# Rebalancing first-expert weight splitting in layer 0 and the score softmax in layer 1 attention across Pool, Vector and Scalar engines

A Trainium2 kernel in raw Bass, reviewed for correctness before it was run.

## The reference

~~~python
import numpy as np
import jax
import jax.numpy as jnp
def _softmax(x, axis=-1):
    return jax.nn.softmax(x, axis=axis)
def _gelu(x):
    return jax.nn.gelu(x, approximate=True)
def _silu(x):
    return jax.nn.silu(x)
def _sigmoid(x):
    return jax.nn.sigmoid(x)
def _layernorm(x, axis=-1, eps=1e-05):
    m = jnp.mean(x, axis=axis, keepdims=True)
    v = jnp.var(x, axis=axis, keepdims=True)
    return (x - m) / jnp.sqrt(v + eps)
def _scatter_add(tgt, idx, src, axis=0):
    return tgt.at[idx].add(src)
def _segment_sum(src, seg, n):
    return jax.ops.segment_sum(src, seg, n)
kernel_name = 'mk_flamingo_gated_d2_seqx_r8_b68cca'
def setup_inputs(seed: int=0):
    np.random.seed(seed)
    _w = jnp.asarray
    def _rec_inputs():
        import jax
        import jax.numpy as jnp
        _rk = jax.random.key(seed)
        x = -0.0002928 + 1 * jax.random.normal(jax.random.fold_in(_rk, 1), (8, 128, 128), jnp.float32)
        _lenS = 128 - jax.random.randint(jax.random.fold_in(_rk, 7), (8,), 0, max(1, 128 // 4) + 1, jnp.int32)
        _lenS2 = 77 - jax.random.randint(jax.random.fold_in(_rk, 8), (8,), 0, max(1, 77 // 4) + 1, jnp.int32)
        _ctx_768P = jax.random.normal(jax.random.fold_in(_rk, 11), (8, 16, 96), jnp.float32)
        _ctx_768c = jax.random.dirichlet(jax.random.fold_in(_rk, 511), 0.3 * jnp.ones((16,), jnp.float32), (8, 77))
        _ctx_768t = jnp.einsum('bsk,bkd->bsd', _ctx_768c, _ctx_768P)
        _ctx_768t = _ctx_768t * jax.lax.rsqrt(jnp.mean(jnp.square(_ctx_768t)) + 1e-12) * 0.953939
        ctx_768 = 2.09791e-05 + 1.00001 * (_ctx_768t + 0.3 * jax.random.normal(jax.random.fold_in(_rk, 611), (8, 77, 96), jnp.float32))
        _g = jax.random.normal(jax.random.fold_in(_rk, 9001), (2, 2), jnp.float32)
        _g = jnp.sign(_g) * jnp.maximum(jnp.abs(_g), 1.0) + (_g == 0) * 1.0
        g_xattn = _g[0]
        g_ffn = _g[1]
        return (x, ctx_768, g_xattn, g_ffn)
    x, ctx_768, g_xattn, g_ffn = _rec_inputs()
    def _L0_xattn_setup():
        import jax, jax.numpy as jnp
        import numpy as np
        HEADS = 8
        DIM_HEAD = 128
        ATTN_MATRIX_SCALE = 1.5
        SCALE = DIM_HEAD ** (-0.5)
        def _split_heads(t):
            b, n, _ = t.shape
            t = t.reshape(b, n, HEADS, DIM_HEAD)
            return t.transpose(2, 0, 1, 3).reshape(HEADS, b * n, DIM_HEAD)
        key = jax.random.key(seed)
        ks = jax.random.split(key, 7)
        b, n, m = (2, 256, 256)
        qd, cd, inner = (128, 96, HEADS * DIM_HEAD)
        x = jax.random.normal(ks[0], (b, n, qd), dtype=jnp.float32)
        context = jax.random.normal(ks[1], (b, m, cd), dtype=jnp.float32)
        Wq = jax.random.normal(ks[2], (qd, inner), dtype=jnp.float32) * qd ** (-0.5)
        Wk = jax.random.normal(ks[3], (cd, inner), dtype=jnp.float32) * cd ** (-0.5)
        Wv = jax.random.normal(ks[4], (cd, inner), dtype=jnp.float32) * cd ** (-0.5)
        Wout = jax.random.normal(ks[5], (inner, qd), dtype=jnp.float32) * inner ** (-0.5)
        bout = jnp.zeros((qd,), dtype=jnp.float32)
        return {'x': x, 'context': context, 'Wq': Wq, 'Wk': Wk, 'Wv': Wv, 'Wout': Wout, 'bout': bout}
    _L0_xattn_all = _L0_xattn_setup()
    _L0_xattn_in = {k: v for k, v in _L0_xattn_all.items() if k in ('Wq', 'Wk', 'Wv', 'Wout', 'bout')}
    del _L0_xattn_all
    def _L0_ffn_setup():
        import math
        import jax, jax.numpy as jnp
        import numpy as np
        TOP_K = 2
        CAP_FACTOR = 1.25
        CLAMP = 10000.0
        key = jax.random.key(seed)
        k1, k2, k3, k4, k5 = jax.random.split(key, 5)
        B, S, D, F, E = (4, 256, 128, 512, 8)
        std = 0.02
        return {'x': jax.random.normal(k1, (B, S, D), dtype=jnp.float32), 'Wr': jax.random.normal(k2, (D, E), dtype=jnp.float32) * std, 'W1': jax.random.normal(k3, (E, D, F), dtype=jnp.float32) * std, 'W3': jax.random.normal(k4, (E, D, F), dtype=jnp.float32) * std, 'W2': jax.random.normal(k5, (E, F, D), dtype=jnp.float32) * std}
    _L0_ffn_all = _L0_ffn_setup()
    _L0_ffn_in = {k: v for k, v in _L0_ffn_all.items() if k in ('Wr', 'W1', 'W3', 'W2')}
    del _L0_ffn_all
    def _L1_xattn_setup():
        import jax, jax.numpy as jnp
        import numpy as np
        HEADS = 16
        DIM_HEAD = 64
        SCALE = DIM_HEAD ** (-0.5)
        QUERY_DIM = 128
        CONTEXT_DIM = 96
        INNER_DIM = HEADS * DIM_HEAD
        key = jax.random.key(seed)
        ks = jax.random.split(key, 7)
        B, Nq, Nk = (8, 512, 77)
        x = jax.random.normal(ks[0], (B, Nq, QUERY_DIM), dtype=jnp.float32)
        context = jax.random.normal(ks[1], (B, Nk, CONTEXT_DIM), dtype=jnp.float32)
        Wq = jax.random.normal(ks[2], (QUERY_DIM, INNER_DIM), dtype=jnp.float32) * QUERY_DIM ** (-0.5)
        Wk = jax.random.normal(ks[3], (CONTEXT_DIM, INNER_DIM), dtype=jnp.float32) * CONTEXT_DIM ** (-0.5)
        Wv = jax.random.normal(ks[4], (CONTEXT_DIM, INNER_DIM), dtype=jnp.float32) * CONTEXT_DIM ** (-0.5)
        Wo = jax.random.normal(ks[5], (INNER_DIM, QUERY_DIM), dtype=jnp.float32) * INNER_DIM ** (-0.5)
        bo = jnp.zeros((QUERY_DIM,), dtype=jnp.float32)
        return {'x': x, 'context': context, 'Wq': Wq, 'Wk': Wk, 'Wv': Wv, 'Wo': Wo, 'bo': bo}
    _L1_xattn_all = _L1_xattn_setup()
    _L1_xattn_in = {k: v for k, v in _L1_xattn_all.items() if k in ('Wq', 'Wk', 'Wv', 'Wo', 'bo')}
    del _L1_xattn_all
    def _L1_ffn_setup():
        import jax, jax.numpy as jnp
        import numpy as np
        B, S, H = (2, 128, 128)
        E, F = (8, 512)
        GATE_TEMP = 0.1
        key = jax.random.key(seed)
        ks = jax.random.split(key, 6)
        s_h = 1.0 / np.sqrt(H)
        s_f = 1.0 / np.sqrt(F)
        return {'hidden_states': jax.random.normal(ks[0], (B, S, H), dtype=jnp.float32), 'w_router': jax.random.normal(ks[1], (H, E), dtype=jnp.float32) * s_h, 'w_gating': jax.random.normal(ks[2], (H, E), dtype=jnp.float32) * s_h, 'w_gate': jax.random.normal(ks[3], (E, H, F), dtype=jnp.float32) * s_h, 'w_up': jax.random.normal(ks[4], (E, H, F), dtype=jnp.float32) * s_h, 'w_down': jax.random.normal(ks[5], (E, F, H), dtype=jnp.float32) * s_f}
    _L1_ffn_all = _L1_ffn_setup()
    _L1_ffn_in = {k: v for k, v in _L1_ffn_all.items() if k in ('w_router', 'w_gating', 'w_gate', 'w_up', 'w_down')}
    del _L1_ffn_all
    return {'x': x, 'ctx_768': ctx_768, 'g_xattn': g_xattn, 'g_ffn': g_ffn, 'L0_xattn_Wq': _L0_xattn_in['Wq'], 'L0_xattn_Wk': _L0_xattn_in['Wk'], 'L0_xattn_Wv': _L0_xattn_in['Wv'], 'L0_xattn_Wout': _L0_xattn_in['Wout'], 'L0_xattn_bout': _L0_xattn_in['bout'], 'L0_ffn_Wr': _L0_ffn_in['Wr'], 'L0_ffn_W1': _L0_ffn_in['W1'], 'L0_ffn_W3': _L0_ffn_in['W3'], 'L0_ffn_W2': _L0_ffn_in['W2'], 'L1_xattn_Wq': _L1_xattn_in['Wq'], 'L1_xattn_Wk': _L1_xattn_in['Wk'], 'L1_xattn_Wv': _L1_xattn_in['Wv'], 'L1_xattn_Wo': _L1_xattn_in['Wo'], 'L1_xattn_bo': _L1_xattn_in['bo'], 'L1_ffn_w_router': _L1_ffn_in['w_router'], 'L1_ffn_w_gating': _L1_ffn_in['w_gating'], 'L1_ffn_w_gate': _L1_ffn_in['w_gate'], 'L1_ffn_w_up': _L1_ffn_in['w_up'], 'L1_ffn_w_down': _L1_ffn_in['w_down']}
def reference(x, ctx_768, g_xattn, g_ffn, L0_xattn_Wq, L0_xattn_Wk, L0_xattn_Wv, L0_xattn_Wout, L0_xattn_bout, L0_ffn_Wr, L0_ffn_W1, L0_ffn_W3, L0_ffn_W2, L1_xattn_Wq, L1_xattn_Wk, L1_xattn_Wv, L1_xattn_Wo, L1_xattn_bo, L1_ffn_w_router, L1_ffn_w_gating, L1_ffn_w_gate, L1_ffn_w_up, L1_ffn_w_down):
    import jax
    import jax.numpy as jnp
    def _L0_xattn_ref(x, context, Wq, Wk, Wv, Wout, bout):
        import jax, jax.numpy as jnp
        import numpy as np
        HEADS = 8
        DIM_HEAD = 128
        ATTN_MATRIX_SCALE = 1.5
        SCALE = DIM_HEAD ** (-0.5)
        def _split_heads(t):
            b, n, _ = t.shape
            t = t.reshape(b, n, HEADS, DIM_HEAD)
            return t.transpose(2, 0, 1, 3).reshape(HEADS, b * n, DIM_HEAD)
        b, n, _ = x.shape
        qh = _split_heads(jnp.einsum('bnq,qi->bni', x, Wq))
        kh = _split_heads(jnp.einsum('bmc,ci->bmi', context, Wk))
        vh = _split_heads(jnp.einsum('bmc,ci->bmi', context, Wv))
        sim = jnp.einsum('hid,hjd->hij', qh, kh) * SCALE
        mean = jnp.mean(sim, axis=-1, keepdims=True)
        sim = (sim - mean) * ATTN_MATRIX_SCALE + mean
        attn = jax.nn.softmax(sim, axis=-1)
        out = jnp.einsum('hij,hjd->hid', attn, vh)
        out = out.reshape(HEADS, b, n, DIM_HEAD).transpose(1, 2, 0, 3)
        out = out.reshape(b, n, HEADS * DIM_HEAD)
        return jnp.einsum('bni,iq->bnq', out, Wout) + bout
    def _L0_ffn_ref(x, Wr, W1, W3, W2):
        import math
        import jax, jax.numpy as jnp
        import numpy as np
        TOP_K = 2
        CAP_FACTOR = 1.25
        CLAMP = 10000.0
        B, S, D = x.shape
        E = Wr.shape[1]
        K = TOP_K
        T = B * S
        cap = max(1, math.ceil(T * K * CAP_FACTOR / E))
        xf = x.reshape(T, D)
        logits = jnp.clip(xf @ Wr, -CLAMP, CLAMP)
        top_v, top_i = jax.lax.top_k(logits, K)
        m = jnp.max(top_v, axis=-1, keepdims=True)
        expv = jnp.exp(top_v - m)
        top_p = expv / (jnp.sum(expv, axis=-1, keepdims=True) + 1e-12)
        Sp = T * K
        experts = top_i.reshape(Sp)
        weights = top_p.reshape(Sp)
        tokens = jnp.repeat(jnp.arange(T), K)
        oh = experts[:, None] == jnp.arange(E)[None, :]
        pos = jnp.sum(jnp.cumsum(oh.astype(jnp.int32), axis=0) * oh, axis=-1) - 1
        kept = pos < cap
        pos_safe = jnp.where(kept, pos, cap)
        xe = jnp.zeros((E, cap + 1, D), x.dtype).at[experts, pos_safe].set(xf[tokens])[:, :cap]
        h = jax.nn.silu(jnp.einsum('ecd,edf->ecf', xe, W1)) * jnp.einsum('ecd,edf->ecf', xe, W3)
        ye = jnp.einsum('ecf,efd->ecd', h, W2)
        yp = ye[experts, jnp.minimum(pos_safe, cap - 1)]
        wk = weights * kept.astype(weights.dtype)
        out = jnp.zeros((T, D), x.dtype).at[tokens].add(wk[:, None] * yp)
        return out.reshape(B, S, D)
    def _L1_xattn_ref(x, context, Wq, Wk, Wv, Wo, bo):
        import jax, jax.numpy as jnp
        import numpy as np
        HEADS = 16
        DIM_HEAD = 64
        SCALE = DIM_HEAD ** (-0.5)
        QUERY_DIM = 128
        CONTEXT_DIM = 96
        INNER_DIM = HEADS * DIM_HEAD
        B, Nq, _ = x.shape
        Nk = context.shape[1]
        q = x @ Wq
        k = context @ Wk
        v = context @ Wv
        q = q.reshape(B, Nq, HEADS, DIM_HEAD).transpose(0, 2, 1, 3)
        k = k.reshape(B, Nk, HEADS, DIM_HEAD).transpose(0, 2, 1, 3)
        v = v.reshape(B, Nk, HEADS, DIM_HEAD).transpose(0, 2, 1, 3)
        sim = jnp.einsum('bhid,bhjd->bhij', q, k) * SCALE
        attn = jax.nn.softmax(sim, axis=-1)
        out = jnp.einsum('bhij,bhjd->bhid', attn, v)
        out = out.transpose(0, 2, 1, 3).reshape(B, Nq, INNER_DIM)
        return out @ Wo + bo
    def _L1_ffn_ref(hidden_states, w_router, w_gating, w_gate, w_up, w_down):
        import jax, jax.numpy as jnp
        import numpy as np
        B, S, H = (2, 128, 128)
        E, F = (8, 512)
        GATE_TEMP = 0.1
        x = hidden_states
        router_probs = jax.nn.softmax(jnp.einsum('bsh,he->bse', x, w_router), axis=-1)
        gate_weights = jax.nn.softmax(jnp.einsum('bsh,he->bse', x, w_gating) / GATE_TEMP, axis=-1)
        g = jnp.einsum('bsh,ehf->ebsf', x, w_gate)
        u = jnp.einsum('bsh,ehf->ebsf', x, w_up)
        h = jax.nn.silu(g) * u
        expert_out = jnp.einsum('ebsf,efh->ebsh', h, w_down)
        cw = router_probs * gate_weights
        cw = cw / (jnp.sum(cw, axis=-1, keepdims=True) + 1e-09)
        out = jnp.einsum('ebsh,bse->bsh', expert_out, cw)
        return out
    x = x + jnp.tanh(g_xattn[0]) * _L0_xattn_ref(_layernorm(x, axis=-1), ctx_768, L0_xattn_Wq, L0_xattn_Wk, L0_xattn_Wv, L0_xattn_Wout, L0_xattn_bout)
    x = x + jnp.tanh(g_ffn[0]) * _L0_ffn_ref(_layernorm(x, axis=-1), L0_ffn_Wr, L0_ffn_W1, L0_ffn_W3, L0_ffn_W2)
    x = x + jnp.tanh(g_xattn[1]) * _L1_xattn_ref(_layernorm(x, axis=-1), ctx_768, L1_xattn_Wq, L1_xattn_Wk, L1_xattn_Wv, L1_xattn_Wo, L1_xattn_bo)
    x = x + jnp.tanh(g_ffn[1]) * _L1_ffn_ref(_layernorm(x, axis=-1), L1_ffn_w_router, L1_ffn_w_gating, L1_ffn_w_gate, L1_ffn_w_up, L1_ffn_w_down)
    return x
_drawn_inputs = setup_inputs
def setup_inputs(seed=0):
    import zlib
    import numpy as np
    out = dict(_drawn_inputs(seed))
    spreads = {'g_ffn': (-1.0, 0.556), 'L0_xattn_bout': (0.0, 0.1), 'L1_xattn_bo': (0.0, 0.295)}
    factors = {'L0_ffn_Wr': 8.0, 'L0_ffn_W1': 7.239, 'L0_ffn_W3': 7.282, 'L0_ffn_W2': 7.225}
    for name, (base, spread) in spreads.items():
        noise = np.random.default_rng([zlib.crc32(name.encode()), seed]).standard_normal(out[name].shape)
        drawn = base * np.exp(spread * noise) if base else spread * noise
        out[name] = jnp.asarray(drawn.astype(out[name].dtype))
    for name, factor in factors.items():
        out[name] = (out[name] * factor).astype(out[name].dtype)
    return out
~~~

## The kernel before

This version passed the check below.

Parts that the change does not touch are left out, as marked.

~~~python
from contextlib import ExitStack
import numpy as np
import concourse.bass as bass
from concourse import mybir
F32 = mybir.dt.float32
F32R = mybir.dt.float32r
BF16 = mybir.dt.bfloat16
U32 = mybir.dt.uint32
ALU = mybir.AluOpType
ACT = mybir.ActivationFunctionType
AX = mybir.AxisListType
P = 128
D = 128
C = 96
B, S, M = 8, 128, 77
T = B * S
TT = T // P
KEYS = B * M
KT = -(-KEYS // P)
KLAST = KEYS - (KT - 1) * P
H0, DH0 = 8, 128
H1, DH1 = 16, 64
E, F = 8, 512
FT = F // P
TOPK = 2
CAP = max(1, -(-T * TOPK * 5 // (4 * E)))
SLOTS = E * CAP
EPS = 1e-5
BANK = 512
# ... lines 30 to 44 left out
class Core:
# ... lines 46 to 49 left out
    def sb(self, name, shape, dt=F32):
        return self.stack.enter_context(self.nc.sbuf_tensor("sb_" + name, shape, dt))
    def split(self, name, shape):
        return Split(self.sb(name + "_hi", shape, F32R)[:], self.sb(name + "_lo", shape, F32R)[:])
    def sem(self, name):
        return self.stack.enter_context(self.nc.semaphore(name))
# ... lines 56 to 81 left out
def prepare0(core, g, io):
    nc = core.nc
    with ExitStack() as stack:
# ... lines 85 to 105 left out
        CTX, WQ, WK, WV, QK, VO, XN = range(7)
        K0 = 7
        V0 = K0 + H0
        JOBS = V0 + KT
# ... lines 110 to 173 left out
        def _(dve):
# ... lines 175 to 177 left out
            for j in range(JOBS):
# ... lines 179 to 181 left out
                if j == QK:
                    dve.wait_ge(wout_hi, 1)
                    dve.tensor_tensor(wout_s.lo, wout[:], f32(wout_s.hi), ALU.subtract).then_inc(wout_lo, 1)
                ps, to, factor = evacuation(j)
                dve.wait_ge(hi_done, j + 1)
                if factor == 1.0:
                    dve.tensor_tensor(to.lo, ps, f32(to.hi), ALU.subtract).then_inc(lo_done, 1)
                else:
                    dve.scalar_tensor_tensor(out=to.lo, in0=ps, scalar=factor, in1=f32(to.hi),
                                             op0=ALU.mult, op1=ALU.subtract).then_inc(lo_done, 1)
        @block.tensor
        def _(pe):
# ... lines 194 to 236 left out
def attention0(core, g, io):
    nc = core.nc
    with ExitStack() as stack:
# ... lines 240 to 251 left out
        UNITS = 2 * H0
        TURNS = TT // 2
        CHUNKS = [(0, 3), (3, KT)]
        DRAIN = 6
# ... lines 256 to 283 left out
        def _(pool):
            for i in range(4):
                pool.memset(weights[i][:, KEYS:KT * P], 0.0).then_inc(pad_done, 1)
            def step(turn, s):
                if s < 2 and not isinstance(turn, int):
                    wait(pool, scores_done, unit(turn, s - 1))
                    at = bass.ds((turn * 2 + s) * P, P)
                    pool.tensor_copy(queries[s].hi, f32(g.xnT.hi[:, at])).then_inc(queries_ready, 1)
                    pool.tensor_copy(queries[s].lo, f32(g.xnT.lo[:, at])).then_inc(queries_ready, 1)
                if exists(turn, s - 2):
                    u = s - 2
# ... lines 295 to 300 left out
        def _(pe):
# ... lines 302 to 309 left out
            def step(turn, s):
                if exists(turn, s):
# ... lines 312 to 314 left out
                    elif s < 2:
                        pe.wait_ge(queries_ready, turn * 4 + 2 * s - 2)
                    wait(pe, exp_done, unit(turn, s - 1))
                    for b in range(2):
                        last = matmul3(pe, scores(s)[:, b, :], q,
                                       g.keys0[:, s // 2, b * half:(b + 1) * half])
                    last.then_inc(scores_done, 1)
                if exists(turn, s - 2):
# ... lines 323 to 326 left out
                    for i, (a, b) in enumerate(CHUNKS):
                        wait(pe, lo_done, unit(turn, u - 1) * 2 + i + 1)
                        for kt in range(a, b):
                            last = pe.transpose(turned_bank(i)[:, (kt - a) * P:(kt - a + 1) * P],
                                                weights[u % 4][:, kt * P:(kt + 1) * P], g.ident[:])
                        last.then_inc(turned, 1)
                if s == 4 and exists(turn, s - 5):
                    pe.wait_ge(out_done, turn)
# ... lines 335 to 347 left out
        def _(act):
            def step(turn, s):
# ... lines 350 to 352 left out
                if exists(turn, s - 2):
# ... lines 354 to 356 left out
                    for i, (a, b) in enumerate(CHUNKS):
                        act.wait_ge(turned, unit(turn, u) * 2 + i + 1)
                        act.copy(weightsT[(u // 2) % 2].hi[:, a:b, u % 2, :],
                                 turned_bank(i)[:, 0:(b - a) * P].rearrange("p (k q) -> p k q", q=P)).then_inc(hi_done, 1)
                if exists(turn, s):
                    act.wait_ge(max_done, unit(turn, s + 1))
                    wait(act, turned, unit(turn, s - 3) * 2)
                    wait(act, recip_done, unit(turn, s - 3))
                    act.activation(weights[s % 4][:, 0:KEYS].rearrange("p (b n) -> p b n", b=2), scores(s),
                                   ACT.Exp, bias=neg_max[:, s % 2:s % 2 + 1],
                                   accum_out=den[:, s % 4:s % 4 + 1]).then_inc(exp_done, 1)
            steps(step, act)
        @block.vector
        def _(dve):
            def step(turn, s):
                if exists(turn, s):
                    dve.wait_ge(scores_done, unit(turn, s + 1))
                    wait(dve, exp_done, unit(turn, s - 1))
                    dve.tensor_reduce(neg_max[:, s % 2:s % 2 + 1], scores(s), AX.XY, ALU.max,
                                      negate=True).then_inc(max_done, 1)
                if exists(turn, s - 2):
                    u = s - 2
                    for i, (a, b) in enumerate(CHUNKS):
                        dve.wait_ge(hi_done, unit(turn, u) * 2 + i + 1)
                        dve.tensor_tensor(weightsT[(u // 2) % 2].lo[:, a:b, u % 2, :],
                                          turned_bank(i)[:, 0:(b - a) * P].rearrange("p (k q) -> p k q", q=P),
                                          f32(weightsT[(u // 2) % 2].hi[:, a:b, u % 2, :]),
                                          ALU.subtract).then_inc(lo_done, 1)
                if exists(turn, s):
                    wait(dve, norm_done, unit(turn, s - 3))
                    dve.wait_ge(exp_done, unit(turn, s + 1))
                    dve.reciprocal(rden[:, s % 4:s % 4 + 1], den[:, s % 4:s % 4 + 1]).then_inc(recip_done, 1)
                if s == 5 and exists(turn, s - 6):
                    dve.wait_ge(back_done, turn)
                    dve.tensor_tensor(g.attended[:, bass.ds((turn - 1) * 2 * D, 2 * D)].rearrange("p (t d) -> p t d", d=D),
                                      back_ps.rearrange("p (t d) -> p t d", d=D),
                                      g.bias0[:].unsqueeze(1).to_broadcast([P, 2, D]), ALU.add).then_inc(attended_done, 1)
            steps(step, dve)
LAYER0_EXPERTS = ("L0_ffn_W1", "L0_ffn_W3", "L0_ffn_W2")
LAYER1_EXPERTS = ("L1_ffn_w_gate", "L1_ffn_w_up", "L1_ffn_w_down")
def load_expert(sp, io, names, e, raw, loaded, which=(0, 1, 2)):
    for n in which:
        w = io[names[n]]
        if n < 2:
            src = w.rearrange("e d f -> (e d) f")[bass.ds(e * D, D), :]
            sp.dma_start(raw[n][:], src).then_inc(loaded, 16)
        else:
            src = w.rearrange("e f d -> (e f) d")[bass.ds(e * F, F), :]
            sp.dma_start(raw[n][:].rearrange("p (t d) -> p t d", d=D),
                         src.rearrange("(t p) d -> p t d", p=P)).then_inc(loaded, 16)
SLOT_TILES = [(0, 112), (112, 216), (216, CAP)]
NSLOT = len(SLOT_TILES)
CREDIT = 16
FIRST_SLOTS, LIKE_SLOTS = SLOT_TILES[0][1], SLOT_TILES[1][1] - SLOT_TILES[1][0]
# ... lines 411 to 417 left out
def dispatch(core, g, io):
    nc = core.nc
    with ExitStack() as stack:
# ... lines 421 to 451 left out
        WQ, WK, WV, QK, K = 0, 1, 2, 3, 4
        QK_B = K + H1 // 4
        VO = K + H1 + 1
        JOBS = VO + 2
        LATE = K + 4
        RING = 3
# ... lines 458 to 494 left out
        def _(pool):
# ... lines 496 to 505 left out
            pool.wait_ge(wo_hi, 1)
            pool.tensor_tensor(wo_s.lo, wo[:], f32(wo_s.hi), ALU.subtract).then_inc(wo_lo, 1)
            pool.wait_ge(g.expert_in_zeroed, 16 * E)
            pool.wait_ge(at_done, 1)
# ... lines 510 to 517 left out
        def _(act):
# ... lines 519 to 527 left out
            for d in range(2):
                act.wait_ge(turned, d + 1)
                act.copy(xnT[:, d * T // 2:(d + 1) * T // 2], turned_ps(d)).then_inc(turned_out, 1)
            for j in range(K, K + RING):
                evacuate(j)
            act.wait_ge(lead_done, 1)
            act.activation(second[:], lead[:], ACT.Exp).then_inc(second_done, 1)
            for j in range(K + RING, JOBS):
                evacuate(j)
        @block.vector
        def _(dve):
            step = Chain(dve, g.dve_steps)
            def evacuate(j):
                ps, to, factor = evacuation(j)
                dve.wait_ge(hi_done, j + 1)
                if factor == 1.0:
                    dve.tensor_tensor(to.lo, ps, f32(to.hi), ALU.subtract).then_inc(lo_done, 1)
                else:
                    for o in range(2):
# ... lines 547 to 562 left out
            for k in range(TOPK):
# ... lines 564 to 571 left out
                if k == 0:
                    step(dve.scalar_tensor_tensor(
                        out=masked[:].rearrange("p t e -> p (t e)"),
                        in0=chosen[:, 0].rearrange("p t e -> p (t e)"), scalar=-4e4,
                        in1=logits[:].rearrange("p t e -> p (t e)"), op0=ALU.mult, op1=ALU.add))
            dve.tensor_tensor(counted[:], chosen[:, 0], chosen[:, 1], ALU.add).then_inc(counted_done, 1)
            dve.tensor_tensor(lead[:], best[:, 1, :], best[:, 0, :], ALU.subtract).then_inc(lead_done, 1)
            step(dve.tensor_scalar(base[:], topped[:], float(-CAP), float(CAP * E), ALU.mult, ALU.add))
            evacuate(K)
# ... lines 581 to 606 left out
        def _(pe):
            def job(j):
# ... lines 609 to 631 left out
                else:
                    h = head(j)
                    pe.wait_ge(lo_done, (QK if h < H1 // 2 else QK_B) + 1)
                    for b in range(2):
                        last = matmul3(pe, ps[:, b, 0:half], qk[:, h // 8, h % 2, h % 8 // 2, :],
# ... lines 637 to 642 left out
            for t in range(TT):
# ... lines 644 to 646 left out
                if t % (TT // 2) == TT // 2 - 1:
                    last.then_inc(turned, 1)
            pe.wait_ge(loaded["wr"], 16)
            for t in range(TT):
# ... lines 651 to 665 left out
def experts0(core, g, io):
    nc = core.nc
    with ExitStack() as stack:
        c = core.scope(stack)
        TILES, NT, FIRST, LIKE = SLOT_TILES, NSLOT, FIRST_SLOTS, LIKE_SLOTS
# ... lines 671 to 704 left out
        def _(sp):
            def step(turn, i, ahead=True):
                e = turn * 2 + i
                if isinstance(turn, int) and turn == 0:
                    return
                sp.wait_ge(up_w_lo, e * 2 - 2)
                load_expert(sp, io, LAYER0_EXPERTS, e, raw[i], w_loaded[i], (0, 1))
                sp.wait_ge(turned, e - 1)
                move_slots(sp, g.expert_in, e, rows[i], r_loaded[i], False)
                sp.wait_ge(down_w_lo, e - 1)
                load_expert(sp, io, LAYER0_EXPERTS, e, raw[i], w2_loaded[i], (2,))
            turns(step, sp)
        @block.gpsimd
        def _(pool):
            def low(i, n):
                i = i % 2
                return pool.tensor_tensor(parts[i][n].lo, raw[i][n][:], f32(parts[i][n].hi), ALU.subtract)
            def up_low(turn, i, n):
                e = turn * 2 + i
                wait(pool, up_done, (e - 1) * FT)
                pool.wait_ge(up_w_hi, e * 2 + n + 1)
                low(i, n).then_inc(up_w_lo, 1)
            def step(turn, i, ahead=True):
                e = turn * 2 + i
                if ahead:
                    up_low(turn, i + 1, 0)
                wait(pool, down_done, e - 1)
                pool.wait_ge(down_w_hi, e + 1)
                low(i, 2).then_inc(down_w_lo, 1)
                if ahead:
                    up_low(turn, i + 1, 1)
            for n in range(2):
                up_low(0, 0, n)
            turns(step, pool)
        @block.scalar
        def _(act):
            def split_weight(turn, i, n):
                e = turn * 2 + i
                act.wait_ge((w_loaded, w2_loaded)[n == 2][i % 2], (turn + (i // 2)) * (16 if n == 2 else 32)
                            + (16 if n == 2 else 32))
                if n == 0:
                    wait(act, up_done, (e - 1) * FT)
                if n == 2:
                    wait(act, down_done, e - 1)
                act.copy(parts[i % 2][n].hi, raw[i % 2][n][:]).then_inc(down_w_hi if n == 2 else up_w_hi, 1)
            def tokens_hi(turn, i):
                act.wait_ge(turned, turn * 2 + i + 1)
                act.copy(tokensT[i % 2].hi, turned_ps).then_inc(turned_hi, 1)
            def hidden_high(turn, i, f):
                if before(turn, i):
                    return
                e = turn * 2 + i
                if f == 0:
                    wait(act, down_done, e - 1)
                act.wait_ge(mult_done, e * FT + f + 1)
                act.copy(hid[i % 2].hi[:, f, :], hidden[f % 2][:]).then_inc(hid_hi, 1)
            def store(turn, i):
# ... lines 762 to 764 left out
                move_slots(act, g.expert_out, turn * 2 + i, result[i % 2], stored[i % 2], True)
            def step(turn, i, ahead=True):
                e = turn * 2 + i
                for f in range(FT):
# ... lines 769 to 794 left out
        def _(dve):
            def tokens_lo(turn, i):
                dve.wait_ge(turned_hi, turn * 2 + i + 1)
                dve.tensor_tensor(tokensT[i % 2].lo, turned_ps, f32(tokensT[i % 2].hi),
                                  ALU.subtract).then_inc(turned_lo, 1)
            def copy_down(turn, i):
                if before(turn, i):
# ... lines 802 to 812 left out
            def hidden_low(turn, i, f):
                if before(turn, i):
                    return
                dve.wait_ge(hid_hi, (turn * 2 + i) * FT + f + 1)
                dve.tensor_tensor(hid[i % 2].lo[:, f, :], hidden[f % 2][:], f32(hid[i % 2].hi[:, f, :]),
                                  ALU.subtract).then_inc(hid_lo, 1)
            def step(turn, i, ahead=True):
                e = turn * 2 + i
                for f in range(FT):
                    n = e * FT + f
                    if f == 0:
                        copy_down(turn, i - 2)
                        hidden_low(turn, i - 1, FT - 1)
                    if f == 2:
                        copy_result(turn, i - 2)
                    if f == 3 and ahead:
                        tokens_lo(turn, i + 1)
                    dve.wait_ge(silu_done, n + 1)
                    wait(dve, hid_lo, n - 1)
                    dve.tensor_tensor(hidden[f % 2][:], silu[f % 2][:], up_bank(f, 1), ALU.mult).then_inc(mult_done, 1)
                    if f > 0:
                        hidden_low(turn, i, f - 1)
            for i in range(2):
                dve.sem_inc(stored[i], CREDIT)
            dve.sem_inc(down_copied, 1)
            tokens_lo(0, 0)
            turns(step, dve)
            hidden_low(E // 2, -1, FT - 1)
            for i in range(2):
                copy_down(E // 2, i - 2)
                copy_result(E // 2, i - 2)
        @block.tensor
        def _(pe):
            def transposes(turn, i):
                e = turn * 2 + i
                pe.wait_ge(r_loaded[i % 2], (turn + i // 2) * 32 + 32)
                wait(pe, turned_lo, e)
                wait(pe, up_done, (e - 1) * FT)
                for s, (a, b) in enumerate(TILES):
                    last = pe.transpose(turned_ps[:, a:b], rows[i % 2][0:b - a, s, :], g.ident[0:b - a, 0:b - a])
                last.then_inc(turned, 1)
            def down(turn, i, f):
                if before(turn, i):
                    return
                e = turn * 2 + i
                if f == 0:
                    pe.wait_ge(down_w_lo, e + 1)
                    wait(pe, down_copied, e)
                pe.wait_ge(hid_lo, e * FT + f + 1)
                last = matmul3(pe, down_ps(i), parts[i % 2][2][:, f * D:(f + 1) * D], hid[i % 2][:, f, :],
# ... lines 863 to 865 left out
            def back(turn, i):
# ... lines 867 to 873 left out
                last.then_inc(back_done, 1)
            def step(turn, i, ahead=True):
                e = turn * 2 + i
                pe.wait_ge(up_w_lo, e * 2 + 2)
                pe.wait_ge(turned_lo, e + 1)
                for f in range(FT):
# ... lines 880 to 896 left out
def combine(core, g, io):
    nc = core.nc
    with ExitStack() as stack:
# ... lines 900 to 912 left out
        JOBS = 2 * B
        RING = 3
# ... lines 915 to 957 left out
        def _(act):
# ... lines 959 to 962 left out
            for d in range(2):
                act.wait_ge(turned, d + 1)
                act.copy(g.xn1T.hi[:, half(d)], turned_ps(d)).then_inc(hi_done, 1)
        @block.vector
        def _(dve):
# ... lines 968 to 977 left out
            step(last)
            dve.tensor_scalar(var_eps[:], moments[:, :, 1], EPS, None, ALU.add).then_inc(var_done, 1)
            dve.wait_ge(rstd_done, 1)
            layernorm_apply(dve, g.x, moments, rstd, xn, xn_done)
# ... lines 982 to 985 left out
        def _(pe):
# ... lines 987 to 995 left out
            for t in range(TT):
                pe.wait_ge(xn_done, t + 1)
                d, at = t // (TT // 2), t % (TT // 2) * P
                last = pe.transpose(turned_ps(d)[:, at:at + P], xn[:, t, :], g.ident[:])
                if t % (TT // 2) == TT // 2 - 1:
                    last.then_inc(turned, 1)
N1 = H1 * M
NT1 = -(-N1 // P)
LAST1 = N1 - (NT1 - 1) * P
def load_values(sp, g, b, i):
    rows = g.values1.rearrange("b n d -> (b n) d")[bass.ds(b * N1, N1), :]
    sp.dma_start(g.raw_values[i][:, 0:NT1 - 1, :],
                 rows[0:(NT1 - 1) * P, :].rearrange("(t p) d -> p t d", p=P)).then_inc(g.values_loaded[i], 16)
    sp.dma_start(g.raw_values[i][0:LAST1, NT1 - 1, :], rows[(NT1 - 1) * P:N1, :]).then_inc(g.values_loaded[i], 16)
def attention1(core, g, io):
    nc = core.nc
    with ExitStack() as stack:
        c = core.scope(stack)
        NT, LAST = NT1, LAST1
        CHUNKS = [(0, 4), (4, 8), (8, NT)]
        xnT, raw_values, values_loaded = g.xn1T, g.raw_values, g.values_loaded
        pad_done = c.sem("e_pad")
        queries = [c.split(f"queries1_{i}", [D, P]) for i in range(2)]
        values = [c.split(f"values1_{i}", [P, NT, D]) for i in range(2)]
        maximum = c.sb("max1", [P, H1])
        den, rden = c.sb("den1", [P, H1]), c.sb("rden1", [P, H1])
        weights = [c.sb(f"weights1_{i}", [P, NT * P]) for i in range(2)]
        by_head = [w[:, 0:N1].rearrange("p (h k) -> p h k", k=M) for w in weights]
        weightsT = c.split("turned1", [P, NT * P])
        queries_ready, v_hi, v_lo = c.sem("e_q"), c.sem("e_vhi"), c.sem("e_vlo")
        scores_done, max_done, sub_done, exp_done = (c.sem("e_" + n) for n in ("scores", "max", "sub", "exp"))
        den_done, rden_done, norm_done = c.sem("e_den"), c.sem("e_rden"), c.sem("e_norm")
        turned, hi_done, lo_done = c.sem("e_turned"), c.sem("e_hi"), c.sem("e_lo")
        pv_done, x_done = c.sem("e_pv"), c.sem("e_x")
        GROUPS = [(0, 0, 6), (1, 6, 12), (2, 12, 16)]
        NC = len(CHUNKS)
        HEADS = [slice(0, 12), slice(12, 16)]
        def scores_views():
            yield g.psum[:, 0:2, 0:6 * M].rearrange("p b (h k) -> p b h k", k=M), slice(0, 12)
            yield g.psum[:, 2:3, 0:4 * M].rearrange("p b (h k) -> p b h k", k=M), slice(12, 16)
        def chunk(p):
            a, z = CHUNKS[p]
            return g.psum[:, 3 + p, 0:(z - a) * P]
        def output(i):
            return g.psum[:, 6 + i, 0:D]
        def turns(step, engine):
            for i in range(2):
                step(0, i, True, False)
            with engine.Fori(1, B // 2) as turn:
                for i in range(2):
                    step(turn, i, True, True)
            for i in range(2):
                step(B // 2, i, False, True)
        def middle(turn, i, new):
            return (new or i == 0) and not (isinstance(turn, int) and turn + i == 0)
        def b_parity(i):
            return (i - 1) % 2
        block = stack.enter_context(nc.Block())
        @block.sync
        def _(sp):
            def step(turn, i, new, old):
                if new and old:
                    b = turn * 2 + i
                    sp.wait_ge(v_lo, b - 1)
# ... lines 1060 to 1062 left out
        def _(pool):
            for i in range(2):
                pool.memset(weights[i][:, N1:NT * P], 0.0).then_inc(pad_done, 1)
            def step(turn, i, new, old):
                if not middle(turn, i, new):
                    return
                b = turn * 2 + i - 1
                j = b_parity(i)
                pool.wait_ge(rden_done, b + 1)
                pool.tensor_tensor(by_head[j], by_head[j], rden[:].unsqueeze(2).to_broadcast([P, H1, M]),
                                   ALU.mult).then_inc(norm_done, 1)
                pool.wait_ge(v_hi, b + 1)
                pool.tensor_tensor(values[j].lo, raw_values[j][:], f32(values[j].hi), ALU.subtract).then_inc(v_lo, 1)
            turns(step, pool)
        @block.scalar
        def _(act):
            def step(turn, i, new, old):
                b = turn * 2 + i
                if old:
                    wait(act, pv_done, b - 1)
                    for p, (a, z) in enumerate(CHUNKS):
                        act.wait_ge(turned, (b - 2) * NC + p + 1)
                        act.copy(weightsT.hi[:, a * P:z * P], chunk(p)).then_inc(hi_done, 1)
                if middle(turn, i, new):
                    j = b_parity(i)
                    act.wait_ge(values_loaded[j], (turn + i) * 32)
                    act.copy(values[j].hi, raw_values[j][:]).then_inc(v_hi, 1)
                if new:
                    for n, hs in enumerate(HEADS):
                        act.wait_ge(sub_done, b * 2 + n + 1)
                        act.activation(by_head[i][:, hs, :], by_head[i][:, hs, :], ACT.Exp).then_inc(exp_done, 1)
            act.sem_inc(pv_done, 1)
            turns(step, act)
        @block.vector
        def _(dve):
            def normalise(b, i):
                for n, hs in enumerate(HEADS):
                    dve.wait_ge(exp_done, b * 2 + n + 1)
                    last = dve.tensor_reduce(den[:, hs], by_head[i % 2][:, hs, :], AX.X, ALU.add)
                last.then_inc(den_done, 1)
                dve.wait_ge(den_done, b + 1)
                wait(dve, norm_done, b)
                dve.reciprocal(rden[:], den[:]).then_inc(rden_done, 1)
            def step(turn, i, new, old):
                b = turn * 2 + i
                if new and not isinstance(turn, int):
                    wait(dve, scores_done, b - 1)
                    at = bass.ds(b * P, P)
                    dve.tensor_copy(queries[i].hi, f32(xnT.hi[:, at])).then_inc(queries_ready, 1)
                    dve.tensor_copy(queries[i].lo, f32(xnT.lo[:, at])).then_inc(queries_ready, 1)
                if middle(turn, i, new):
                    normalise(b - 1, i - 1)
                if old:
                    for p, (a, z) in enumerate(CHUNKS):
                        dve.wait_ge(hi_done, (b - 2) * NC + p + 1)
                        dve.tensor_tensor(weightsT.lo[:, a * P:z * P], chunk(p), f32(weightsT.hi[:, a * P:z * P]),
                                          ALU.subtract).then_inc(lo_done, 1)
                if new:
                    dve.wait_ge(scores_done, b + 1)
                    wait(dve, sub_done, b * 2)
                    for ps, hs in scores_views():
                        last = dve.tensor_reduce(maximum[:, hs].rearrange("p (b h) -> p b h", b=ps.shape[1]),
                                                 ps, AX.X, ALU.max)
                    last.then_inc(max_done, 1)
                    dve.wait_ge(max_done, b + 1)
                    wait(dve, turned, (b - 1) * NC)
                    for ps, hs in scores_views():
                        nb = ps.shape[1]
                        dve.tensor_tensor(
                            by_head[i][:, hs, :].rearrange("p (b h) k -> p b h k", b=nb), ps,
                            maximum[:, hs].rearrange("p (b h) -> p b h", b=nb).unsqueeze(3)
                            .to_broadcast([P, nb, ps.shape[2], M]), ALU.subtract).then_inc(sub_done, 1)
                if old:
                    dve.wait_ge(pv_done, b)
                    rows = g.x[:, bass.ds(b - 2, 1), :].rearrange("p o d -> p (o d)")
                    dve.scalar_tensor_tensor(out=rows, in0=output(i), scalar=g.gates[:, 1:2], in1=rows,
                                             op0=ALU.mult, op1=ALU.add).then_inc(x_done, 1)
            turns(step, dve)
        @block.tensor
        def _(pe):
            def step(turn, i, new, old):
                b = turn * 2 + i
                if old:
                    pe.wait_ge(norm_done, b - 1)
                    for p, (a, z) in enumerate(CHUNKS):
                        for t in range(a, z):
                            last = pe.transpose(chunk(p)[:, (t - a) * P:(t - a + 1) * P],
                                                weights[i][:, t * P:(t + 1) * P], g.ident[:])
                        last.then_inc(turned, 1)
                if new:
                    q = queries[i]
                    if isinstance(turn, int):
                        q = xnT[:, b * P:(b + 1) * P]
                    else:
                        pe.wait_ge(queries_ready, b * 2 - 2)
                    wait(pe, sub_done, b * 2)
                    for bank, a, z in GROUPS:
                        last = matmul3(pe, g.psum[:, bank, 0:(z - a) * M], q,
                                       g.keys1[:, bass.ds(b, 1), a:z, :].view("p o h k -> p (o h k)"))
                    last.then_inc(scores_done, 1)
                if old:
                    pe.wait_ge(v_lo, b - 1)
                    wait(pe, x_done, b - 1)
                    for p, (a, z) in enumerate(CHUNKS):
                        pe.wait_ge(lo_done, (b - 2) * NC + p + 1)
                        for t in range(a, z):
                            rows = P if t < NT - 1 else LAST
                            last = matmul3(pe, output(i), weightsT[0:rows, t * P:(t + 1) * P],
                                           values[i][0:rows, t, :], start=t == 0, stop=t == NT - 1)
                    last.then_inc(pv_done, 1)
            pe.sem_inc(x_done, 2)
            pe.wait_ge(pad_done, 2)
            turns(step, pe)
def experts1(core, g, io, out):
    nc = core.nc
    with ExitStack() as stack:
        c = core.scope(stack)
        HALF = T // 2
        HT = TT // 2
        UNITS = FT * 2
        raw, w_loaded = g.expert_w, g.expert1_w_loaded
        xnT = c.split("xn2T", [D, T])
# ... lines 1185 to 1219 left out
        with ExitStack() as head_stack:
# ... lines 1221 to 1241 left out
            def _(act):
                act.wait_ge(w_loaded[0], 48)
                for n in range(3):
                    weight_high(act, 0, n).then_inc(down_w_hi if n == 2 else up_w_hi, 1)
                act.wait_ge(r_loaded, 32)
                act.copy(routers.hi, routers_raw[:]).then_inc(r_hi, 1)
                for d in range(2):
                    act.wait_ge(turned, d + 1)
                    act.copy(xnT.hi[:, half(d)], turned_ps(d)).then_inc(hi_done, 1)
            @block.vector
            def _(dve):
                step = Chain(dve, g.dve_steps)
                layernorm_stats(dve, step, g.x, stats, moments, var_eps).then_inc(var_done, 1)
                dve.wait_ge(w_loaded[0], 48)
                for n in range(2):
                    dve.wait_ge(up_w_hi, n + 1)
                    last = weight_low(dve, 0, n)
                last.then_inc(up_w_lo, 1)
                dve.wait_ge(r_loaded, 32)
                dve.wait_ge(r_hi, 1)
# ... lines 1262 to 1268 left out
            def _(pe):
                for t in range(TT):
                    pe.wait_ge(xn_done, t + 1)
                    last = pe.transpose(turned_ps(t // HT)[:, t % HT * P:(t % HT + 1) * P], xn[:, t, :], g.ident[:])
                    if t % HT == HT - 1:
                        last.then_inc(turned, 1)
        def turns(step, engine):
            for i in range(2):
# ... lines 1277 to 1289 left out
        def _(sp):
# ... lines 1291 to 1293 left out
            def step(turn, i, drain=False):
# ... lines 1295 to 1297 left out
                if isinstance(turn, int) and turn == 0:
# ... lines 1299 to 1303 left out
                    return
                sp.wait_ge(up_w_lo, e - 1)
                sp.wait_ge(down_w_lo, e - 1)
                load_expert(sp, io, LAYER1_EXPERTS, e, raw[i], w_loaded[i])
# ... lines 1308 to 1316 left out
        def _(pool):
            def step(turn, i, drain=False):
                e = turn * 2 + i
                if not drain and ahead(turn, i):
                    wait(pool, up_done, e * UNITS)
                    for n in range(2):
                        pool.wait_ge(up_w_hi, (e + 1) * 2 + n + 1)
                        last = weight_low(pool, i + 1, n)
                    last.then_inc(up_w_lo, 1)
                if not first(turn, i) and not drain:
                    for d in range(2):
                        pool.wait_ge(mixed_done, (e - 1) * 2 + d + 1)
                        wait(pool, sum_done, (e - 2) * 2 + d + 1)
                        pool.tensor_tensor(total[:, half(d)], total[:, half(d)], mixed[d][:],
                                           ALU.add).then_inc(sum_done, 1)
                if not drain and ahead(turn, i):
                    wait(pool, down_done, e * 2)
# ... lines 1334 to 1338 left out
        def _(act):
            def split_weight(turn, i, n):
                e = turn * 2 + i
                if n == 0:
                    act.wait_ge(w_loaded[i % 2], (turn + i // 2) * 48 + 48)
                    wait(act, up_done, (e - 1) * UNITS)
                if n == 2:
                    wait(act, down_done, (e - 1) * 2)
                weight_high(act, i, n).then_inc(down_w_hi if n == 2 else up_w_hi, 1)
            def hidden_high(turn, i, u):
                act.wait_ge(mult_done, (turn * 2 + i) * UNITS + u + 1)
# ... lines 1350 to 1368 left out
            act.activation(probs[:, :, 0, :], probs[:, :, 0, :], ACT.Exp)
            act.activation(probs[:, :, 1, :], probs[:, :, 1, :], ACT.Exp, scale=10.0).then_inc(exp_done, 1)
            turns(step, act)
        @block.vector
        def _(dve):
            chain = Chain(dve, g.dve_steps)
            def softmaxes(stage):
                if stage == 0:
                    dve.wait_ge(exp_done, 1)
                    chain(dve.tensor_reduce(sums[:], probs[:], AX.X, ALU.add))
                    chain(dve.reciprocal(rsums[:], sums[:]))
# ... lines 1380 to 1383 left out
                if stage == 2:
# ... lines 1385 to 1387 left out
                    dve.tensor_tensor(mix[:].rearrange("p e t -> p t e"), both[:],
                                      rbsum[:].unsqueeze(2).to_broadcast([P, TT, E]), ALU.mult).then_inc(mix_done, 1)
                if stage == 5:
                    dve.wait_ge(mix_turned, 1)
                    dve.tensor_copy(mixT[:], mixT_ps).then_inc(mixT_done, 1)
            def hidden_low(turn, i, u):
                dve.wait_ge(hid_hi, (turn * 2 + i) * UNITS + u + 1)
                dve.tensor_tensor(hid[i % 2].lo[:, u // 2, half(u % 2)], hidden[u % 2][:],
                                  f32(hid[i % 2].hi[:, u // 2, half(u % 2)]), ALU.subtract).then_inc(hid_lo, 1)
            def step(turn, i, drain=False):
                e = turn * 2 + i
# ... lines 1399 to 1419 left out
            dve.tensor_tensor(probs[:], logits_ps, top[:].unsqueeze(3).to_broadcast([P, TT, 2, E]),
                              ALU.subtract).then_inc(shifted, 1)
            turns(step, dve)
            for n in range(4):
# ... lines 1424 to 1426 left out
                dve.tensor_tensor(rows, g.psum[:, n, :].rearrange("p (t d) -> p t d", d=D), rows,
                                  ALU.add).then_inc(x_done, 1)
        @block.tensor
        def _(pe):
            def step(turn, i, drain=False):
                e = turn * 2 + i
                if not drain:
                    pe.wait_ge(up_w_lo, e + 1)
                for u in range(UNITS):
                    n = e * UNITS + u
# ... lines 1437 to 1473 left out
def alloc(core, nc):
# ... lines 1475 to 1477 left out
    g.psum = core.stack.enter_context(nc.psum_tensor("ps_all", [P, 8, BANK], F32))
# ... lines 1479 to 1498 left out
    g.expert_in = nc.dram_tensor("expert_in", [SLOTS, D], F32, kind="Internal").ap()
    g.expert_out = nc.dram_tensor("expert_out", [SLOTS, D], F32, kind="Internal").ap()
    g.values1 = nc.dram_tensor("values1", [B, H1 * M, D], F32, kind="Internal").ap()
    g.mix = nc.dram_tensor("mix", [E, T], F32, kind="Internal").ap()
# ... lines 1503 to 1544 left out
def dump(core, ap, out):
    with core.nc.semaphore("dump") as s, core.nc.Block() as block:
# ... lines 1547 to 1550 left out
_INS = ["x", "ctx_768", "g_xattn", "g_ffn",
# ... lines 1552 to 1555 left out
def kernel(**inputs):
# ... lines 1557 to 1560 left out
    for name in _INS:
        a = np.ascontiguousarray(inputs[name])
        arrays[f"in_{name}_dram"] = a
        io[name] = nc.dram_tensor(f"in_{name}_dram", a.shape, mybir.dt.from_np(a.dtype), kind="ExternalInput").ap()
    out = nc.dram_tensor("out_dram", (B, S, D), F32, kind="ExternalOutput").ap()
# ... lines 1566 to 1569 left out
~~~

## The change

In `experts0` the low half of expert 0's second up-projection weight moves from the Pool engine to the Vector engine, so the two halves are computed side by side and the first matmuls start sooner. In `attention1` the last four heads no longer pass through a Vector subtraction. ScalarE reads their scores straight from PSUM bank 2, applies the negated row maximum as the bias of `Exp`, and takes the denominators from `accum_out`. The other twelve heads keep the shift-then-exp path, and the semaphore counts are adjusted to one subtraction and two exp signals per batch.

~~~diff
--- before.py
+++ after.py
@@ -732,10 +732,9 @@
                 pool.wait_ge(down_w_hi, e + 1)
                 low(i, 2).then_inc(down_w_lo, 1)
                 if ahead:
                     up_low(turn, i + 1, 1)
-            for n in range(2):
-                up_low(0, 0, n)
+            up_low(0, 0, 0)
             turns(step, pool)
         @block.scalar
         def _(act):
             def split_weight(turn, i, n):
@@ -834,8 +833,11 @@
                         hidden_low(turn, i, f - 1)
             for i in range(2):
                 dve.sem_inc(stored[i], CREDIT)
             dve.sem_inc(down_copied, 1)
+            dve.wait_ge(w_loaded[0], 32)
+            dve.wait_ge(up_w_hi, 2)
+            dve.tensor_tensor(parts[0][1].lo, raw[0][1][:], f32(parts[0][1].hi), ALU.subtract).then_inc(up_w_lo, 1)
             tokens_lo(0, 0)
             turns(step, dve)
             hidden_low(E // 2, -1, FT - 1)
             for i in range(2):
@@ -1016,9 +1018,9 @@
         xnT, raw_values, values_loaded = g.xn1T, g.raw_values, g.values_loaded
         pad_done = c.sem("e_pad")
         queries = [c.split(f"queries1_{i}", [D, P]) for i in range(2)]
         values = [c.split(f"values1_{i}", [P, NT, D]) for i in range(2)]
-        maximum = c.sb("max1", [P, H1])
+        maximum, neg_max = c.sb("max1", [P, 12]), c.sb("neg_max1", [P, 4])
         den, rden = c.sb("den1", [P, H1]), c.sb("rden1", [P, H1])
         weights = [c.sb(f"weights1_{i}", [P, NT * P]) for i in range(2)]
         by_head = [w[:, 0:N1].rearrange("p (h k) -> p h k", k=M) for w in weights]
         weightsT = c.split("turned1", [P, NT * P])
@@ -1028,12 +1030,11 @@
         turned, hi_done, lo_done = c.sem("e_turned"), c.sem("e_hi"), c.sem("e_lo")
         pv_done, x_done = c.sem("e_pv"), c.sem("e_x")
         GROUPS = [(0, 0, 6), (1, 6, 12), (2, 12, 16)]
         NC = len(CHUNKS)
-        HEADS = [slice(0, 12), slice(12, 16)]
-        def scores_views():
-            yield g.psum[:, 0:2, 0:6 * M].rearrange("p b (h k) -> p b h k", k=M), slice(0, 12)
-            yield g.psum[:, 2:3, 0:4 * M].rearrange("p b (h k) -> p b h k", k=M), slice(12, 16)
+        SHIFTED, BIASED = 12, 4
+        shifted_ps = g.psum[:, 0:2, 0:6 * M].rearrange("p b (h k) -> p b h k", k=M)
+        biased_ps = g.psum[:, 2, 0:BIASED * M].rearrange("p (h k) -> p h k", k=M)
         def chunk(p):
             a, z = CHUNKS[p]
             return g.psum[:, 3 + p, 0:(z - a) * P]
         def output(i):
@@ -1087,20 +1088,24 @@
                     j = b_parity(i)
                     act.wait_ge(values_loaded[j], (turn + i) * 32)
                     act.copy(values[j].hi, raw_values[j][:]).then_inc(v_hi, 1)
                 if new:
-                    for n, hs in enumerate(HEADS):
-                        act.wait_ge(sub_done, b * 2 + n + 1)
-                        act.activation(by_head[i][:, hs, :], by_head[i][:, hs, :], ACT.Exp).then_inc(exp_done, 1)
+                    act.wait_ge(max_done, b + 1)
+                    wait(act, turned, (b - 1) * NC)
+                    for k in range(BIASED):
+                        h = SHIFTED + k
+                        last = act.activation(by_head[i][:, h, :], g.psum[:, 2, k * M:(k + 1) * M], ACT.Exp,
+                                              bias=neg_max[:, k:k + 1], accum_out=den[:, h:h + 1])
+                    last.then_inc(exp_done, 1)
+                    act.wait_ge(sub_done, b + 1)
+                    act.activation(by_head[i][:, 0:SHIFTED, :], by_head[i][:, 0:SHIFTED, :], ACT.Exp).then_inc(exp_done, 1)
             act.sem_inc(pv_done, 1)
             turns(step, act)
         @block.vector
         def _(dve):
             def normalise(b, i):
-                for n, hs in enumerate(HEADS):
-                    dve.wait_ge(exp_done, b * 2 + n + 1)
-                    last = dve.tensor_reduce(den[:, hs], by_head[i % 2][:, hs, :], AX.X, ALU.add)
-                last.then_inc(den_done, 1)
+                dve.wait_ge(exp_done, b * 2 + 2)
+                dve.tensor_reduce(den[:, 0:SHIFTED], by_head[i % 2][:, 0:SHIFTED, :], AX.X, ALU.add).then_inc(den_done, 1)
                 dve.wait_ge(den_done, b + 1)
                 wait(dve, norm_done, b)
                 dve.reciprocal(rden[:], den[:]).then_inc(rden_done, 1)
             def step(turn, i, new, old):
@@ -1118,21 +1123,16 @@
                         dve.tensor_tensor(weightsT.lo[:, a * P:z * P], chunk(p), f32(weightsT.hi[:, a * P:z * P]),
                                           ALU.subtract).then_inc(lo_done, 1)
                 if new:
                     dve.wait_ge(scores_done, b + 1)
-                    wait(dve, sub_done, b * 2)
-                    for ps, hs in scores_views():
-                        last = dve.tensor_reduce(maximum[:, hs].rearrange("p (b h) -> p b h", b=ps.shape[1]),
-                                                 ps, AX.X, ALU.max)
-                    last.then_inc(max_done, 1)
+                    dve.tensor_reduce(maximum[:].rearrange("p (b h) -> p b h", b=2), shifted_ps, AX.X, ALU.max)
+                    dve.tensor_reduce(neg_max[:], biased_ps, AX.X, ALU.max, negate=True).then_inc(max_done, 1)
                     dve.wait_ge(max_done, b + 1)
                     wait(dve, turned, (b - 1) * NC)
-                    for ps, hs in scores_views():
-                        nb = ps.shape[1]
-                        dve.tensor_tensor(
-                            by_head[i][:, hs, :].rearrange("p (b h) k -> p b h k", b=nb), ps,
-                            maximum[:, hs].rearrange("p (b h) -> p b h", b=nb).unsqueeze(3)
-                            .to_broadcast([P, nb, ps.shape[2], M]), ALU.subtract).then_inc(sub_done, 1)
+                    dve.tensor_tensor(
+                        by_head[i][:, 0:SHIFTED, :].rearrange("p (b h) k -> p b h k", b=2), shifted_ps,
+                        maximum[:].rearrange("p (b h) -> p b h", b=2).unsqueeze(3)
+                        .to_broadcast([P, 2, SHIFTED // 2, M]), ALU.subtract).then_inc(sub_done, 1)
                 if old:
                     dve.wait_ge(pv_done, b)
                     rows = g.x[:, bass.ds(b - 2, 1), :].rearrange("p o d -> p (o d)")
                     dve.scalar_tensor_tensor(out=rows, in0=output(i), scalar=g.gates[:, 1:2], in1=rows,
@@ -1154,10 +1154,12 @@
                     if isinstance(turn, int):
                         q = xnT[:, b * P:(b + 1) * P]
                     else:
                         pe.wait_ge(queries_ready, b * 2 - 2)
-                    wait(pe, sub_done, b * 2)
+                    wait(pe, sub_done, b)
                     for bank, a, z in GROUPS:
+                        if bank == 2:
+                            wait(pe, exp_done, b * 2 - 1)
                         last = matmul3(pe, g.psum[:, bank, 0:(z - a) * M], q,
                                        g.keys1[:, bass.ds(b, 1), a:z, :].view("p o h k -> p (o h k)"))
                     last.then_inc(scores_done, 1)
                 if old:
~~~

## The check

The check is the build for the chip, then a run in the instruction-level simulator with its race detector on. The run must end, and the outputs must be finite and agree with the reference within bounds. The ways it can end:

A. it passes
B. a data race: two accesses to the same memory (SBUF, PSUM or DRAM) that nothing orders, a PSUM bank conflict among them
C. a semaphore race: a wait that different increments can meet, or an increment or clear that is not ordered with a wait and can change what the wait sees
D. deadlock or hang: instructions wait on each other for ever, whether the build finds the cycle, the simulator stops, or the run times out
E. NaN or inf turns up in an output or on the way
F. wrong values: finite, but they differ from the reference by more than the check allows
G. a read of memory that was never written or still holds another tile's data, or an access out of bounds
H. the build refuses the kernel: no space, an operand or instruction that the hardware rules do not allow, or a check of the builder such as low-precision accumulation
I. the chip stops the program with an error

## The review, before the run

**attention1, PSUM banks 0 to 2.** PE rewrites banks 0 and 1 after `wait(pe, sub_done, b)`. `sub_done` now rises once per batch, so value b means batch b-1 is subtracted. Bank 2 has a new reader, ScalarE. PE takes `wait(pe, exp_done, b * 2 - 1)` before that bank, and the biased exps of batch b-1 signal exactly 2(b-1)+1. The Vector maximum over bank 2 precedes those exps through `max_done`. Vector on banks 0-1 and ScalarE on bank 2 do not collide. Safe.

**maximum, neg_max.** The Vector self-wait on `sub_done` is gone. `scores_done >= b+1` implies that PE saw `sub_done >= b`, so rewriting `maximum` is ordered after the previous subtraction. `neg_max` is rewritten only after PE saw the previous biased exps. The subtraction still waits on `max_done`, whose increment sits on the second of two in-order reductions. Safe.

**den.** ScalarE writes columns 12-15 after `max_done >= b+1`. On Vector, the reciprocal of batch b-1 precedes that reduction. `normalise` waits for `exp_done >= b*2+2`, so both exp groups are visible. Vector writes only columns 0-11. Safe.

**by_head.** ScalarE's new PSUM-to-SBUF write takes `wait(act, turned, (b - 1) * NC)`, so the transposes of batch b-2 have finished. Heads 0-11 and 12-15 occupy disjoint bytes. Pool normalises after `rden_done`, which follows both exps. Safe.

**Shapes, numerics and cycles.** [P,2,6,77] reduces to [P,2,6] and [P,4,77] to [P,4]. `negate=True` with a bias and `accum_out` is already used in `attention0`. PE scores of b need ScalarE's biased exps of b-1, which need only earlier PE work, so no cycle appears. The negative count at b = 0 goes through the same `wait` helper that already receives `(e-1)*FT` at e = 0.

**experts0, up_w_lo.** This semaphore had one producer, Pool, so its value named a prefix of Pool's program: 2 meant both halves of expert 0. It now has two producers in the same block.

- Pool increments after `up_low(0, 0, 0)`, then after `up_low(0, 1, 0)`.
- Vector increments after `parts[0][1].lo`, gated by `up_w_hi >= 2`.

Pool's second increment is gated by `up_w_hi >= 3`; its `up_done` count is (1-1)*FT = 0. Nothing on Pool waits for Vector. If ScalarE splits expert 1's first weight before it waits for any expert 0 up-projection, Pool alone can bring the semaphore to 2.

Two waits then lose their meaning. PE's `pe.wait_ge(up_w_lo, e * 2 + 2)` at e = 0 passes without Vector's half. The data there is still covered, because `turned_lo` comes from a later Vector instruction. SP's `sp.wait_ge(up_w_lo, e * 2 - 2)` at e = 2 also wants 2. It then reloads `raw[0][1]`, which Vector may still be reading, and nothing else orders those two. The same reload raises `w_loaded[0]`, on which Vector waits for 32.

Timing probably favours Vector, since one Vector pass should finish before two Pool passes. A happens-before checker does not accept timing. The escape is ScalarE's step: if `split_weight(0, 1, 0)` follows the first `up_done` wait, Pool's second increment is transitively after Vector's. That body is not shown. The waits inside `split_weight` do not force it, because at e = 1 its `up_done` count is 0.

**Rest of experts0.** Operands match Pool's `low`. Vector's wait on `up_w_hi` depends only on ScalarE's prologue, so it should not hang.

Least trust: the shared `up_w_lo` and the waits for value 2.

A 0.39, B 0.06, C 0.47, D 0.03, E 0.01, F 0.01, G 0.01, H 0.02, I 0.00

Forecast: C

## The result

The version failed with a semaphore race.

~~~text
SemaphoreRace: Pool (I-3103) increments semaphore 169:d_uwlo from 2 to 3 and is not ordered after SP (I-6952)'s wait for it >= 2, which can be met by DVE (I-3467) (incremented it to 2) and also by this update: on hardware the wait may pass after either.
~~~

## The repair

A later version passed the same check. Against the failing version:

~~~diff
--- before.py
+++ after.py
@@ -728,18 +728,19 @@
                 e = turn * 2 + i
                 if ahead:
                     up_low(turn, i + 1, 0)
                 wait(pool, down_done, e - 1)
                 pool.wait_ge(down_w_hi, e + 1)
                 low(i, 2).then_inc(down_w_lo, 1)
                 if ahead:
                     up_low(turn, i + 1, 1)
             up_low(0, 0, 0)
+            pool.wait_ge(up_w_lo, 2)
             turns(step, pool)
         @block.scalar
         def _(act):
             def split_weight(turn, i, n):
                 e = turn * 2 + i
                 act.wait_ge((w_loaded, w2_loaded)[n == 2][i % 2], (turn + (i // 2)) * (16 if n == 2 else 32)
                             + (16 if n == 2 else 32))
                 if n == 0:
                     wait(act, up_done, (e - 1) * FT)
~~~

## Why

The fault is in `experts0`. The change gave the semaphore `up_w_lo` a second producer; the tool prints it as `d_uwlo`, a name set in lines left out.

Before the change Pool made every increment, with `up_low(0, 0, n)` for both n and then `up_low` inside `turns(step, pool)`. A value of 2 could then only mean that both low halves of expert 0 were written. After the change Pool makes the first increment with `up_low(0, 0, 0)`. Vector makes one with `dve.tensor_tensor(parts[0][1].lo, ...).then_inc(up_w_lo, 1)`. Pool goes straight on into `turns(step, pool)`.

Pool's second increment is `up_low(turn, i + 1, 0)` at turn 0, i = 0, so e = 1 inside `up_low`. Its two waits are `wait(pool, up_done, (e - 1) * FT)`, a count of 0, and `pool.wait_ge(up_w_hi, e * 2 + n + 1)`, a count of 3. ScalarE increments `up_w_hi`. Neither wait mentions Vector.

SP returns early at turn 0, so its first wait here is at turn 1, i = 0, e = 2. There `sp.wait_ge(up_w_lo, e * 2 - 2)` asks for 2. That is the tool's "SP (I-6952)'s wait for it >= 2".

In the run the order was Pool to 1, Vector (I-3467) to 2, Pool (I-3103) to 3. Vector adds only once, so the third increment is Pool's second. Nothing ordered it after Vector's, so it could equally have been the step from 1 to 2. SP's wait could then pass with Vector's half still missing. Behind that wait stands `load_expert(..., raw[i], w_loaded[i], (0, 1))`, which overwrites `raw[0][1]`, the tensor Vector is subtracting from.

The repair is one line, `pool.wait_ge(up_w_lo, 2)`, placed between `up_low(0, 0, 0)` and `turns(step, pool)`. Ahead of it only two increments exist, Pool's first and Vector's one, so Pool passes only when both are in. Every later Pool increment therefore follows Vector's, and 2 again means that both halves are done. Pool's first and Vector's may come in either order, which does no harm, because no wait on `up_w_lo` in the code shown asks for just 1.

This is a cure: SP's reload now follows Vector's read in every legal order. PE's `pe.wait_ge(up_w_lo, e * 2 + 2)`, which asks for 2 at e = 0, regains its meaning by the same line.

The `attention1` edits have nothing to do with it. The repair leaves them as they were and that version passed. Vector's part of the split also stayed as written.

Some things are not settled. ScalarE's step body is left out, so where it makes the third `up_w_hi` increment cannot be read; the message only shows that no ordering came through it. Why SP's wait was reported, and not PE's wait for the same value, is also not shown.

## On a chip

It could do harm. The engines run independently and are ordered only by semaphores, as the Trainium skill says in "Trainium Architecture — The Big Picture", so if Pool made its second increment before Vector finished, SP's DMA could replace `raw[0][1]` under Vector's read and spoil expert 0's low half. The message says that on hardware SP's wait may pass after either increment, but in the simulated run Vector came first, and no run on a chip is shown.

## The review in hindsight

The review named the cause and chose the right letter. The deciding step was to ask what the value 2 still meant: "It now has two producers in the same block", followed by "Pool alone can bring the semaphore to 2". It then found the waiter the tool names, `sp.wait_ge(up_w_lo, e * 2 - 2)` at e = 2, and the reload of `raw[0][1]` behind it.

It also refused to rest on timing. It expected Vector to come first, which the run bore out, and still held that a happens-before checker would object.

The large chance kept for a pass came from one open point, whether ScalarE's order made Pool's second increment follow Vector's. That body is left out, so the doubt was fair. The message closes it: no such ordering existed. Its clearance of the `attention1` edits is supported by the repaired version, which keeps them and passed.

## What to carry to other kernels

When work moves to another engine but keeps signalling the same counting semaphore, list for each awaited value every set of increments that can reach it. With one in-order producer a count names a prefix of its program; with two it need not, and where one of them waits for the other, check which values that wait really orders. Check waits on engines the change did not touch, such as a DMA queue that recycles the buffer. A run in which the right engine happens to come first does not prove the order.
